# A change to a kernel

A Trainium2 kernel in raw Bass. Each change is traced through the code before it is run; then its result is given, and at the end why.

## The inputs

From the reference program:

~~~python
kernel_name = 'mk_lm_tower_d1_tok_ids512_r4_c87c1f'
~~~

The reference program's inputs, by name, type and shape:

~~~text
x: int32 [2, 2048]
L0_tok_W: float32 [128, 50257]
L0_tok_b: float32 [128]
L0_attn_w_qkv: float32 [128, 384]
L0_attn_w_out: float32 [128, 128]
L0_attn_b_out: float32 [128]
L0_attn_norm_g: float32 [1, 8, 1, 1]
L0_attn_norm_b: float32 [1, 8, 1, 1]
L0_ffn_ln_g: float32 [128]
L0_ffn_ln_b: float32 [128]
L0_ffn_Wq: float32 [128, 128]
L0_ffn_Wk: float32 [128, 128]
L0_ffn_Wv: float32 [128, 128]
L0_ffn_Wo: float32 [128, 128]
L0_ffn_qn_g: float32 [64]
L0_ffn_kn_g: float32 [64]
L0_ffn_gate_W: float32 [128, 8]
L0_ffn_gate_b: float32 [8]
L0_ffn_W1: float32 [8, 128, 512]
L0_ffn_b1: float32 [8, 512]
L0_ffn_W2: float32 [8, 512, 128]
L0_ffn_b2: float32 [8, 128]
~~~

## The kernel

This version passes the check below. Parts that the changes do not touch are left out, as marked.

~~~python
from contextlib import ExitStack
import numpy as np
import concourse.bass as bass
from concourse import mybir
F32 = mybir.dt.float32
F16 = mybir.dt.float16
I32 = mybir.dt.int32
ALU = mybir.AluOpType
ACT = mybir.ActivationFunctionType
AX = mybir.AxisListType.X
P = 128
B, N, D = 2, 2048, 128
NT = N // P
T = B * NT
HA, DA = 8, 16
HS, DS = 2, 64
E, FF = 8, 512
FT = FF // P
NQ = N // 512
CH = 512
LN_EPS = 1e-5
DOT_EPS = 1e-8 * D
L2_EPS = 1e-12
NEG = -60000.0
WS = 64.0
VW = 2 * DS + 1
C_ID, C_U, C_L, C_LAST, C_BLK, C_HEAD, C_INV, C_POS = 0, 128, 256, 384, 512, 640, 648, 664
C_END = C_POS + NT * D
R_TB, R_BO, R_GB, R_NG, R_NB = 0, 128, 256, 264, 272
R_END = 280
K_LG, K_LB, K_QG, K_KG, K_B1 = 0, 1, 2, 3, 4
K_END = K_B1 + E * FT
def tower(nc, ids, emb_rows, consts, consts16, rows, cols, w_qkv, w_out, w_sm, w_o, w_gate, w12_rows, b2, out):
    with ExitStack() as ctx:
        def sb(name, shape, dt=F32):
            return ctx.enter_context(nc.sbuf_tensor(name, shape, dt))
        def sem(name):
            return ctx.enter_context(nc.semaphore(name))
        cst = sb("cst", [P, C_END])
        c16 = sb("c16", [P, 3 * P], F16)
        row = sb("row", [P, R_END])
        col = sb("col", [P, K_END])
# ... lines 43 to 55 left out
        h_all = sb("h_all", [P, T, D])
        khl = sb("khl", [P, HS, B * N], F16)
        kh1 = sb("kh1", [DS + 1, HS, B * N], F16)
        qhh = sb("qhh", [P, HS, B * N], F16)
        ql = sb("ql", [DS + 1, HS, B * N], F16)
        v16 = sb("v16", [P, T, HS, VW], F16)
        y2 = sb("y2", [P, B * N])
        yhi = y2[:, 0:B * N // 2].bitcast(F16)
        ylo = y2[:, B * N // 2:].bitcast(F16)
        arena = sb("arena", [P, 2 * E * FF])
        w12 = arena[:].bitcast(F16).rearrange("p (w z d) -> p w z d", z=2, d=D)
        ident = cst[:, C_ID:C_ID + P]
        upper = cst[:, C_U:C_U + P]
# ... lines 69 to 74 left out
        neg_qk = c16[:, P:2 * P]
        neg_kq = c16[:, 2 * P:3 * P]
        taken = [0]
        def early(*dims):
            n = int(np.prod(dims))
            piece = arena[:, taken[0]:taken[0] + n]
            taken[0] += n
            assert taken[0] <= 2 * E * FF
            names_ = "abcd"[:len(dims)]
            return piece if len(dims) == 1 else piece.rearrange(
                f"p ({' '.join(names_)}) -> p {' '.join(names_)}", **dict(zip(names_[1:], dims[1:])))
        xn = [early(B, D) for i in range(2)]
        xnT = [early(B, P) for i in range(2)]
        xsT = [early(B, P) for i in range(2)]
        qkT = [early(2, B, P) for i in range(2)]
        qkv = [early(B, 3, D) for i in range(2)]
        hb = [early(B, D) for i in range(2)]
        prod = early(B, 2, D)
        ao = early(B, D)
        ao2 = early(B, D)
        aoT = early(B, P)
        xall = [early(B, 4, D) for i in range(2)]
        st6 = sb("st6", [P, B, 6])
        mv = [sb(f"mv{i}", [P, B, 2]) for i in range(2)]
        rs = [sb(f"rs{i}", [P, B]) for i in range(2)]
        x0 = sb("x0", [P, B])
        sg = sb("sg", [P, B, 2, D])
        ab = sb("ab", [P, B, 2, HA])
        sm = sb("sm", [P, 8, B, HA])
        blkbuf = y2[:, 0:B * HA * P].rearrange("p (b h j) -> p b h j", b=B, h=HA)
        dtm = y2[:, B * HA * P:].rearrange("p (b h j) -> p b h j", b=B, h=HA)
        sq = sb("sq", [P, B, HA, P])
        st2 = sb("st2", [P, 2, B, 6])
        mv2 = [sb(f"mv2{i}", [P, B, 2]) for i in range(2)]
        rr = [sb(f"rr{i}", [P, 4, B]) for i in range(2)]
        x2 = [sb(f"x2{i}", [P, B, D]) for i in range(2)]
        hxT = [sb(f"hxT{i}", [P, B, P]) for i in range(2)]
        qk2 = sb("qk2", [P, B, 4 * DS])
        ss = sb("ss", [P, 2, 3, B * 4])
        qkn = sb("qkn", [P, B, 4, 2, DS])
        mx = sb("mx", [P, 4, NQ])
        mpad = sb("mpad", [P, HS, 4, DS + 1], F16)
        p32 = sb("p32", [P, 3, CH])
        phi = sb("phi", [P, 4, CH], F16)
        plo = sb("plo", [P, 4, CH], F16)
        mall = sb("mall", [P, 4])
        rl = sb("rl", [P, 4])
        och = sb("och", [P, 4, D])
        gt = sb("gt", [P, 4, 4, E])
        gl = sb("gl", [P, 4, 4])
        gT = sb("gT", [E, CH])
        sqf = sq[:].rearrange("p b h j -> p (b h j)")
        stage = [sqf[:, 0:512], sqf[:, 512:1024]]
        scaled = [sqf[:, 1024:1536], sqf[:, 1536:2048]]
        oT, y32 = scaled
        hid = cst[:, C_POS:C_POS + 4 * CH].rearrange("p (u t) -> p u t", u=4)
        hhi = sqf[:, 0:2 * CH].bitcast(F16).rearrange("p (u t) -> p u t", u=4)
        hlo = sqf[:, 2 * CH:4 * CH].bitcast(F16).rearrange("p (u t) -> p u t", u=4)
        gs = sb("gs", [P, B * NQ, 4, E])
        ps = ctx.enter_context(nc.psum_tensor("ps", [P, 8, 512], F32))
        names = """load_c load_w load_s load_stage load_stage1 split_done gathered0 gathered1 gathered setup
            stats veps rstd hb_ready xn_ready xnT_ps xnT_sb x0_link xsT_sb qkT_ps qkT_sb qkv_ps qkv_sb
            blk_ready dt_ps dt_sb sq_ready state_ps sg_ready x_ps var_ready r_ready gr_ready grmu_ready
            coef ao_ready aoT_ps aoT_sb pr_ps h1_ready attn0 attnT0_ps attnT0_sb front_link core_link direct_link
            pos_ready stats2 st2_link rr_link rr_ready x2_ready x2T_ps hxT_sb qkv2_ps sqqk ss_ready rn_link rn_ready
            qkn_ready vhi_ready vlo_ready qkd_ps hi_ready lo_ready kh1_ready
            sm_ps sm_used max_link mneg mrow_ps mrow_sb s_ps p_ready plo_pool plo_dve scaled_ready pv_done o_link o_used
            oT_ps oT_sb y_ps yhi_ready ylo_ready lg_ps lg_link lg_ready eg_ready gate_ready gT_ps gT_sb b2_ps h2_ready
            split_link hid_ps hid_ready hhi_ready hlo_even hlo_odd l2_link x_sb v_link ao_link w2_done eo_used stored"""
        S = {name: sem(name) for name in names.split()}
        NPIECE = 2 * E * FF // 512
        STAGED = ["load_stage", "load_stage1"]
        RING = 4
        QB = [1, 5]
        MB = [2, 3, 5]
        HBANK = [0, 1, 4, 5]
        NEXP = B * NQ * E
        ds = bass.ds
        block = ctx.enter_context(nc.Block())
        @block.sync
        def _(sp):
            sp.dma_start(idx[:], ids).then_inc(S["load_c"], 16)
            sp.dma_start(row[:], rows).then_inc(S["load_w"], 16)
            sp.dma_start(cst[:], consts).then_inc(S["load_w"], 16)
            sp.dma_start(wqkv[:].rearrange("p a d -> p (a d)"), w_qkv).then_inc(S["load_w"], 16)
            sp.dma_start(col[:], cols).then_inc(S["load_w"], 16)
            sp.dma_start(wout[:], w_out).then_inc(S["load_w"], 16)
# ... lines 162 to 173 left out
            for c in range(NQ):
                with sp.Fori(0, B) as b:
                    sp.wait_ge(S["eo_used"], (2 * c + b + 1) * E * 4 + 8)
                    for r in range(4):
                        sp.dma_start(out[ds(b * N + c * CH + r * P, P), :],
                                     h_all[:, ds(8 * c + 2 * r + b, 1), :].rearrange("p a d -> p (a d)")
                                     ).then_inc(S["stored"], 16)
            sp.wait_ge(S["stored"], 16 * 4 * B * NQ)
        @block.gpsimd
        def _(pool):
            g = nc.gpsimd
            pool.wait_ge(S["load_c"], 16)
            def gather(t0, t1):
                for t in range(t0, t1):
                    g.indirect_dma_start(out=h_all[:, t, :], out_offset=None, in_=emb_rows,
                                         in_offset=bass.IndirectOffsetOnAxis(ap=idx[:, t:t + 1], axis=0)
                                         ).then_inc(S["gathered0" if t < B else "gathered1" if t < 8 else "gathered"], 16)
# ... lines 191 to 200 left out
            def front(c, par):
                pool.wait_ge(S["stats"], c + 1)
                g.tensor_tensor(rs[par][:], mv[par][:, :, 1], ln_eps, ALU.add).then_inc(S["veps"], 1)
                pool.wait_ge(S["veps"], c + 1)
                g.tensor_tensor(rs[par][:], rs[par][:], mhalf[:, 0:B], ALU.pow).then_inc(S["rstd"], 1)
            def out_bias(c, par, first=False):
                if not first:
                    pool.wait_ge(S["h1_ready"], c - 1)
                g.tensor_tensor(hb[par], h_all[:, ds(2 * c, 2), :],
                                row[:, R_BO:R_BO + D].unsqueeze(1).to_broadcast([P, B, D]),
                                ALU.add).then_inc(S["hb_ready"], 1)
            def shifted(c, par):
                pool.wait_ge(S["xnT_sb"], c + 1)
                g.tensor_tensor(xsT[par], xnT[par], x0[:].unsqueeze(2).to_broadcast([P, B, P]), ALU.subtract
                                ).then_inc(S["xsT_sb"], 1)
            def q_blocks(c, par, first=False):
                pool.wait_ge(S["qkT_sb"], c + 1)
                for b in range(B):
                    if not first:
                        pool.wait_ge(S["dt_ps"], 2 * c + b - 1)
                    g.tensor_tensor(blkbuf[:, b],
                                    qkT[par][:, 1 if first else 0, b, :].unsqueeze(1).to_broadcast([P, HA, P]),
                                    head.unsqueeze(2).to_broadcast([P, HA, P]), ALU.mult
                                    ).then_inc(S["blk_ready"], 1)
            def coefs(c):
                pool.wait_ge(S["var_ready"], c + 1)
                g.tensor_tensor(sm[:, 4], sm[:, 3], mhalf[:].rearrange("p (b h) -> p b h", b=B),
                                ALU.pow).then_inc(S["r_ready"], 1)
                pool.wait_ge(S["r_ready"], c + 1)
                g.tensor_tensor(sm[:, 5], sm[:, 4], row[:, R_NG:R_NG + HA].unsqueeze(1).to_broadcast([P, B, HA]),
                                ALU.mult).then_inc(S["gr_ready"], 1)
                pool.wait_ge(S["gr_ready"], c + 1)
                g.tensor_tensor(sm[:, 6], sm[:, 5], sm[:, 0], ALU.mult).then_inc(S["grmu_ready"], 1)
                pool.wait_ge(S["grmu_ready"], c + 1)
                g.tensor_tensor(sm[:, 7], row[:, R_NB:R_NB + HA].unsqueeze(1).to_broadcast([P, B, HA]), sm[:, 6],
                                ALU.subtract).then_inc(S["coef"], 1)
            front(0, 0)
            gather(9, 11)
# ... lines 239 to 278 left out
                a, b_, c_ = rr[par][:, 0], rr[par][:, 1], rr[par][:, 2]
                g.tensor_tensor(a, var, ln_eps, ALU.add).then_inc(S["rr_link"], 1)
                pool.wait_ge(S["rr_link"], k + 1)
                g.tensor_tensor(b_, a, mhalf[:, 0:B], ALU.pow).then_inc(S["rr_link"], 1)
                pool.wait_ge(S["rr_link"], k + 2)
                g.tensor_tensor(a, var, b_, ALU.mult).then_inc(S["rr_link"], 1)
                pool.wait_ge(S["rr_link"], k + 3)
                g.tensor_tensor(c_, a, b_, ALU.mult).then_inc(S["rr_link"], 1)
                pool.wait_ge(S["rr_link"], k + 4)
                g.tensor_tensor(c_, c_, ln_eps, ALU.add).then_inc(S["rr_link"], 1)
                pool.wait_ge(S["rr_link"], k + 5)
                g.tensor_tensor(a, c_, mhalf[:, 0:B], ALU.pow).then_inc(S["rn_link"], 1)
                pool.wait_ge(S["rn_link"], c + 1)
                g.tensor_tensor(rr[par][:, 3], a, b_, ALU.mult).then_inc(S["rr_ready"], 1)
            def l2_factors(c, par):
                pool.wait_ge(S["ss_ready"], c + 1)
                g.tensor_tensor(ss[:, par, 1], ss[:, par, 0], l2_eps, ALU.add).then_inc(S["l2_link"], 1)
                pool.wait_ge(S["l2_link"], c + 1)
                g.tensor_tensor(ss[:, par, 2], ss[:, par, 1], mhalf[:, 0:8], ALU.pow).then_inc(S["rn_ready"], 1)
            for i in range(3):
                both_norms(i, i % 2)
            l2_factors(0, 0)
            def weights_low(c, par):
                pool.wait_ge(S["scaled_ready"], c + 1)
                piece = w12[:, ds(c * 4, 4), :, :]
                g.tensor_tensor(piece[:, :, 1, :], scaled[par].rearrange("p (w d) -> p w d", d=D), piece[:, :, 0, :],
                                ALU.subtract).then_inc(S["split_done"], 1)
            def step_a2(c, par, left=3):
                if left >= 1:
                    l2_factors(c + 1, 1 - par)
                if left >= 3:
                    both_norms(c + 3, 1 - par)
                weights_low(c, par)
            with pool.Fori(0, NT - 5, 2) as c:
                for u in range(2):
                    step_a2(c + u, u)
            for c in range(NT - 4, NT):
                step_a2(c, c % 2, NT - 1 - c)
            for k in range(NSTEP + LAG + 5 * YGAP + 3):
                if k < NSTEP and on_pool(k):
                    lo = STEPS[k][2] * P
                    pool.wait_ge(S["p_ready"], k + 1)
                    if k >= 4:
                        pool.wait_ge(S["pv_done"], k - 3)
                    g.tensor_tensor(plo[:, k % 4, lo:], p32[:, k % 3, lo:], phi[:, k % 4, lo:], ALU.subtract
                                    ).then_inc(S["plo_pool"], 1)
                for m in range(B * NQ):
                    if k == YAT[m] + 2 * YGAP:
                        pool.wait_ge(S["yhi_ready"], m + 1)
                        g.tensor_tensor(ylo[:, m * CH:(m + 1) * CH], y32, yhi[:, m * CH:(m + 1) * CH],
                                        ALU.subtract).then_inc(S["ylo_ready"], 1)
            with pool.Fori(0, NEXP) as n:
                for f in range(0, FT, 2):
                    pool.wait_ge(S["hhi_ready"], n * FT + f + 1)
                    pool.wait_ge(S["w2_done"], n * FT + f + 1)
                    g.tensor_tensor(hlo[:, f], hid[:, f], hhi[:, f], ALU.subtract).then_inc(S["hlo_even"], 1)
        @block.scalar
        def _(act):
            a = nc.scalar
            def front(c, par):
                act.wait_ge(S["xnT_ps"], c + 1)
                a.copy(xnT[par].rearrange("p b t -> p (b t)"), ps[:, 0, 0:B * P]).then_inc(S["xnT_sb"], 1)
                queries_keys(c, par)
            def queries_keys(c, par, read=False):
                act.wait_ge(S["qkT_ps"], c + 1)
                a.copy(qkT[par].rearrange("p a b t -> p (a b t)"), ps[:, 1, :]).then_inc(S["qkT_sb"], 1)
                if read:
                    act.wait_ge(S["var_ready"], c - 1)
                for b in range(B):
                    act.wait_ge(S["qkv_ps"], 2 * c + b + 1)
                    a.copy(qkv[par][:, b].rearrange("p a d -> p (a d)"), ps[:, 2, 0:3 * D]).then_inc(S["qkv_sb"], 1)
            def sums_out(c, cur, first=False):
                act.wait_ge(S["x_ps"], 2 * c + 2)
                if not first:
                    act.wait_ge(S["ao_ready"], c)
                if first:
                    a.copy(xall[cur][:, :, 0:2, :], ps[:, 5:7, 0:2 * D].rearrange("p b (a d) -> p b a d", d=D))
                    a.copy(xall[cur][:, :, 3, :], ps[:, 5:7, 3 * D:]).then_inc(S["x_sb"], 1)
                else:
                    a.copy(xall[cur].rearrange("p b a d -> p b (a d)"), ps[:, 5:7, :]).then_inc(S["x_sb"], 1)
            def ao_out(c):
                act.wait_ge(S["aoT_ps"], c + 1)
                a.copy(aoT.rearrange("p b t -> p (b t)"), ps[:, 0, B * P:]).then_inc(S["aoT_sb"], 1)
            a.preload_act_table(ACT.Exp)
            front(0, 0)
            front(1, 1)
            for b in range(B):
# ... lines 366 to 369 left out
            def step_a(c, nxt, more=True, first=False):
                if not first:
                    sums_out(c - 1, nxt)
                if more:
                    act.wait_ge(S["xnT_ps"], c + 2)
                    a.copy(xnT[nxt].rearrange("p b t -> p (b t)"), ps[:, 0, 0:B * P]).then_inc(S["xnT_sb"], 1)
                    queries_keys(c + 1, nxt, read=not first)
                ao_out(c - 1)
# ... lines 378 to 385 left out
            def normed_T(c, par):
                act.wait_ge(S["x2T_ps"], c + 1)
                a.activation(hxT[par][:].rearrange("p b t -> p (b t)"), ps[:, 0, 0:B * P],
                             ACT.Identity, bias=col[:, K_LB:K_LB + 1], scale=col[:, K_LG:K_LG + 1]
                             ).then_inc(S["hxT_sb"], 1)
            def squares(c, par, first=False):
                act.wait_ge(S["qkv2_ps"], c + 1)
                if not first:
                    act.wait_ge(S["ss_ready"], c)
                a.activation(qk2[:], ps[:, QB[par]:QB[par] + B, 0:2 * D], ACT.Square).then_inc(S["sqqk"], 1)
                a.copy(v16[:, ds(2 * c, B), :, 0:DS],
                       ps[:, QB[par]:QB[par] + B, 2 * D:3 * D].rearrange("p b (h d) -> p b h d", h=HS)).then_inc(S["vhi_ready"], 1)
            def high_qk(c):
                for b in range(B):
                    act.wait_ge(S["qkd_ps"], 2 * c + b + 1)
                    at = ds(b * N + c * P, P)
                    a.activation(qhh[:, :, at], ps[:, 3 + b, 0:2 * P].rearrange("p (h t) -> p h t", h=HS),
                                 ACT.Copy, scale=qkg8[:])
                    a.activation(kh1[0:DS, :, at], ps[0:DS, 3 + b, 2 * P:4 * P].rearrange("p (h t) -> p h t", h=HS),
                                 ACT.Copy, scale=col[0:DS, K_KG:K_KG + 1])
                    a.activation(khl[:, :, at], ps[:, 3 + b, 2 * P:4 * P].rearrange("p (h t) -> p h t", h=HS),
                                 ACT.Copy, scale=col[:, K_KG:K_KG + 1]).then_inc(S["hi_ready"], 1)
            def weights_high(c, par):
                act.wait_ge(S[STAGED[par]], 8 * (c - par) + 16)
                act.wait_ge(S["split_done"], c + 1)
                st = stage[par].rearrange("p (w d) -> p w d", d=D)
                a.activation(w12[:, ds(c * 4, 4), 0, :], st, ACT.Copy, scale=WS)
                a.activation(scaled[par], stage[par], ACT.Copy, scale=WS).then_inc(S["scaled_ready"], 1)
            act.wait_ge(S["h1_ready"], NT)
            normed_T(0, 0)
            normed_T(1, 1)
            squares(0, 0, first=True)
            def step_a2(c, par, left=3):
                if left >= 1:
                    squares(c + 1, 1 - par)
                high_qk(c)
                if left >= 2:
                    normed_T(c + 2, par)
                weights_high(c, par)
            with act.Fori(0, NT - 5, 2) as c:
                for u in range(2):
                    step_a2(c + u, u)
            for c in range(NT - 4, NT):
                step_a2(c, c % 2, NT - 1 - c)
            def max_row(it):
                c, b, h = ITEMS[it]
                act.wait_ge(S["mrow_ps"], it + 1)
                a.copy(ql[DS:DS + 1, h, b * N + c * CH:b * N + (c + 1) * CH], ps[DS:DS + 1, 4, :]
                       ).then_inc(S["mrow_sb"], 1)
            max_row(0)
            for k in range(NSTEP + LAG + 5 * YGAP + 3):
                if k < NSTEP:
                    it, kt, r0, diag = STEPS[k]
                    lo = r0 * P
                    act.wait_ge(S["s_ps"], k + 1)
                    if k >= 3:
                        act.wait_ge(S[low_sem(k - 3)], low_count(k - 3))
                    if k >= 4:
                        act.wait_ge(S["pv_done"], k - 3)
                    a.activation(p32[:, k % 3, lo:], ps[:, k % 2, lo:], ACT.Exp)
                    a.activation(phi[:, k % 4, lo:], ps[:, k % 2, lo:], ACT.Exp).then_inc(S["p_ready"], 1)
                    if k + 2 in FIRST:
                        max_row(FIRST.index(k + 2))
                for m in range(B * NQ):
                    j = (k - YAT[m]) / YGAP
                    if j == 1:
                        act.wait_ge(S["oT_ps"], m + 1)
                        a.copy(oT, ps[:, 4, :]).then_inc(S["oT_sb"], 1)
                    if j == 2:
                        act.wait_ge(S["y_ps"], m + 1)
                        if m:
                            act.wait_ge(S["ylo_ready"], m)
                        a.copy(y32, ps[:, 4, :])
                        a.copy(yhi[:, m * CH:(m + 1) * CH], ps[:, 4, :]).then_inc(S["yhi_ready"], 1)
                    if j == 3:
                        act.wait_ge(S["lg_ready"], m + 1)
                        a.activation(gt[:, 1], gt[:, 0], ACT.Exp).then_inc(S["eg_ready"], 1)
                    if j == 4:
                        act.wait_ge(S["gT_ps"], m + 1)
                        a.copy(gT[:], ps[0:E, 4, :]).then_inc(S["gT_sb"], 1)
            a.preload_act_table(ACT.Gelu_apprx_tanh)
            with act.Fori(0, NEXP) as n:
                for f in range(FT):
                    act.wait_ge(S["hid_ps"], n * FT + f + 1)
                    act.wait_ge(S["hlo_even" if f % 2 == 0 else "hlo_odd"], 2 * n + f // 2 + 1)
                    a.activation(hid[:, f], ps[:, HBANK[f], :], ACT.Gelu_apprx_tanh,
                                 bias=col[:, ds(K_B1 + (n % E) * FT + f, 1)], scale=1.0 / WS
                                 ).then_inc(S["hid_ready"], 1)
        @block.vector
        def _(dve):
            v = nc.vector
            for i, (name, size) in enumerate([("hid_ready", RING), ("w2_done", RING), ("hlo_even", 2), ("hlo_odd", 2),
                                              ("eo_used", 8), ("qkn_ready", 1), ("lo_ready", 1), ("vlo_ready", 1),
                                              ("split_done", 2)]):
                v.memset(credit[:, i:i + 1], 0.0).then_inc(S[name], size)
            v.memset(kh1[DS:DS + 1, :, :], 1.0).then_inc(S["pos_ready"], 1)
            dve.wait_ge(S["load_w"], 80)
            v.tensor_scalar(qkg8[:], col[:, K_QG:K_QG + 1], float(DS) ** 0.5, None, ALU.mult).then_inc(S["pos_ready"], 1)
            v.tensor_tensor(pos, pos, row[:, R_TB:R_TB + D].unsqueeze(1).to_broadcast([P, NT, D]),
                            ALU.add).then_inc(S["pos_ready"], 1)
            dve.wait_ge(S["pos_ready"], 3)
            def embed(c, par):
                h = h_all[:, ds(2 * c, 2), :]
# ... lines 489 to 500 left out
            def normed(c, par):
                dve.wait_ge(S["rstd"], c + 1)
                dve.wait_ge(S["stats"], c + 1)
                for b in range(B):
                    last = v.tensor_scalar(xn[par][:, b], h_all[:, ds(2 * c + b, 1), :].rearrange("p a d -> p (a d)"),
                                           mv[par][:, b, 0:1], rs[par][:, b:b + 1], ALU.subtract, ALU.mult)
                last.then_inc(S["xn_ready"], 1)
            def state_out(c):
                dve.wait_ge(S["state_ps"], 2 * c + B)
                for b in range(B):
                    v.tensor_tensor(sg[:, b], ps[:, 7, b * 2 * D:(b + 1) * 2 * D].rearrange("p (a d) -> p a d", d=D),
                                    blk.unsqueeze(1).to_broadcast([P, 2, D]), ALU.mult).then_inc(S["sg_ready"], 1)
            def h1_out(c, par):
                dve.wait_ge(S["pr_ps"], c + 1)
                dve.wait_ge(S["hb_ready"], c + 1)
                v.tensor_tensor(h_all[:, ds(2 * c, 2), :], ps[:, 0, B * P:].rearrange("p (b d) -> p b d", b=B),
                                hb[par], ALU.add).then_inc(S["h1_ready"], 1)
# ... lines 518 to 529 left out
            def link(ins):
                nonlocal links
                links += 1
                ins.then_inc(S["direct_link"], 1)
                dve.wait_ge(S["direct_link"], links)
# ... lines 535 to 540 left out
            for b in range(B):
                dve.wait_ge(S["dt_sb"], b + 1)
                link(v.tensor_reduce(sm[:, 1, b], dtm[:, b], AX, ALU.add))
                link(v.tensor_scalar(sm[:, 0, b], sm[:, 1, b], inv0, None, ALU.mult))
                link(v.tensor_tensor(sq[:, b], dtm[:, b], sm[:, 0, b].unsqueeze(2).to_broadcast([P, HA, P]), ALU.subtract))
                v.tensor_tensor(dtm[:, b], sq[:, b], low_h, ALU.mult).then_inc(S["attn0"], 1)
                dve.wait_ge(S["attn0"], b + 1)
# ... lines 548 to 566 left out
            def variances(c, cur):
# ... lines 568 to 581 left out
                dve.wait_ge(S["core_link"], k + 4)
                v.scalar_tensor_tensor(sm[:, 1], ab[:, :, 1], inv, sm[:, 2].rearrange("p b h -> p b h"), ALU.mult, ALU.subtract
                                       ).then_inc(S["v_link"], 1)
                dve.wait_ge(S["v_link"], c)
# ... lines 586 to 614 left out
            def stats2(c, par):
                for b in range(B):
                    last = v.bn_stats(st2[:, par, b], h_all[:, ds(2 * c + b, 1), :].rearrange("p a d -> p (a d)"))
                last.then_inc(S["st2_link"], 1)
                dve.wait_ge(S["st2_link"], c + 1)
                v.memset(credit[:, 13:14], 0.0)
                for b in range(B):
                    last = v.bn_aggr(mv2[par][:, b], st2[:, par, b])
                last.then_inc(S["stats2"], 1)
            def normed2(c, par):
                dve.wait_ge(S["rr_ready"], c + 1)
                for b in range(B):
                    last = v.tensor_scalar(x2[par][:, b], h_all[:, ds(2 * c + b, 1), :].rearrange("p a d -> p (a d)"),
                                           mv2[par][:, b, 0:1], rr[par][:, 3, b:b + 1], ALU.subtract, ALU.mult)
                last.then_inc(S["x2_ready"], 1)
            def sum_squares(c, par):
                dve.wait_ge(S["sqqk"], c + 1)
                v.tensor_reduce(ss[:, par, 0], qk2[:].rearrange("p b (g e) -> p (b g) e", e=DS), AX, ALU.add
                                ).then_inc(S["ss_ready"], 1)
            def low_v(c, par):
                dve.wait_ge(S["vhi_ready"], c + 1)
                v.tensor_tensor(v16[:, ds(2 * c, B), :, DS + 1:],
                                ps[:, QB[par]:QB[par] + B, 2 * D:3 * D].rearrange("p b (h e) -> p b h e", h=HS),
                                v16[:, ds(2 * c, B), :, 0:DS], ALU.subtract).then_inc(S["vlo_ready"], 1)
            def unit_qk(c, par):
                dve.wait_ge(S["rn_ready"], c + 1)
                for b in range(B):
                    v.tensor_tensor(qkn[:, b], ps[:, QB[par] + b, 0:2 * D].rearrange("p (g e) -> p g e", e=DS)
                                    .unsqueeze(2).to_broadcast([P, 4, 2, DS]),
                                    ss[:, par, 2, 4 * b:4 * b + 4].unsqueeze(2).unsqueeze(3)
                                    .to_broadcast([P, 4, 2, DS]), ALU.mult).then_inc(S["qkn_ready"], 1)
            def low_qk(c):
                for b in range(B):
                    at = ds(b * N + c * P, P)
                    dve.wait_ge(S["hi_ready"], 2 * c + b + 1)
                    v.scalar_tensor_tensor(ql[0:DS, :, at], ps[0:DS, 3 + b, 0:2 * P].rearrange("p (h t) -> p h t", h=HS),
                                           qkg8[0:DS], qhh[0:DS, :, at], ALU.mult, ALU.subtract)
                    v.scalar_tensor_tensor(khl[DS:, :, at], ps[DS:, 3 + b, 2 * P:].rearrange("p (h t) -> p h t", h=HS),
                                           col[DS:, K_KG:K_KG + 1], khl[DS:, :, at], ALU.mult, ALU.subtract
                                           ).then_inc(S["lo_ready"], 1)
            dve.wait_ge(S["h1_ready"], NT)
# ... lines 656 to 662 left out
            def step_a2(c, par, left=3):
                unit_qk(c, par)
                if left >= 2:
                    normed2(c + 2, par)
                if left >= 1:
                    sum_squares(c + 1, 1 - par)
                if left >= 3:
                    stats2(c + 3, 1 - par)
                low_qk(c)
                if left >= 1:
                    low_v(c + 1, 1 - par)
            with dve.Fori(0, NT - 5, 2) as c:
                for u in range(2):
                    step_a2(c + u, u)
            for c in range(NT - 4, NT):
                step_a2(c, c % 2, NT - 1 - c)
            def row_max(it, part):
                r, kb, w, k = part
                dve.wait_ge(S["sm_ps"], k + 1)
                v.tensor_reduce(mx[:, r, kb:kb + 1], ps[:, MB[k % 3], 0:w], AX, ALU.max).then_inc(S["sm_used"], 1)
                c, _, h = ITEMS[it]
                if (r, kb) == (3, c):
                    dve.wait_ge(S["sm_used"], k + 1)
                    v.tensor_reduce(mall[:], mx[:, :, 0:c + 1], AX, ALU.max).then_inc(S["max_link"], 1)
                    dve.wait_ge(S["max_link"], it + 1)
                    if it >= HS:
                        dve.wait_ge(S["mrow_ps"], it - 1)
                    v.tensor_scalar(mpad[:, h, :, DS], mall[:], -1.0, None, ALU.mult).then_inc(S["mneg"], 1)
            def head_out(it):
                c, b, h = ITEMS[it]
                m = it // HS
                dve.wait_ge(S["pv_done"], (FIRST + [NSTEP])[it + 1])
                if h == 0 and m:
                    dve.wait_ge(S["oT_ps"], m)
                o = ps[:, 6 + it % 2, 0:4 * (DS + 1)].rearrange("p (r e) -> p r e", r=4)
                v.reciprocal(rl[:], o[:, :, DS]).then_inc(S["o_link"], 1)
                dve.wait_ge(S["o_link"], it + 1)
                v.tensor_tensor(och[:, :, h * DS:(h + 1) * DS], o[:, :, 0:DS],
                                rl[:].unsqueeze(2).to_broadcast([P, 4, DS]), ALU.mult).then_inc(S["o_used"], 1)
            for part in MPARTS[0]:
                row_max(0, part)
            for k in range(NSTEP + LAG + 5 * YGAP + 3):
                for it, part in MSLOT.get(k, ()):
                    row_max(it, part)
                if k < NSTEP and not on_pool(k):
                    lo = STEPS[k][2] * P
                    dve.wait_ge(S["p_ready"], k + 1)
                    if k >= 4:
                        dve.wait_ge(S["pv_done"], k - 3)
                    v.tensor_tensor(plo[:, k % 4, lo:], p32[:, k % 3, lo:], phi[:, k % 4, lo:], ALU.subtract
                                    ).then_inc(S["plo_dve"], 1)
                for it in range(len(ITEMS)):
                    if k == OAT[it]:
                        head_out(it)
                for m in range(B * NQ):
                    j = (k - YAT[m]) / YGAP
                    if j == 3:
                        dve.wait_ge(S["lg_ps"], m + 1)
                        v.tensor_tensor(gt[:, 2], ps[:, 4, 0:4 * E].rearrange("p (r e) -> p r e", e=E),
                                        row[:, R_GB:R_GB + E].unsqueeze(1).to_broadcast([P, 4, E]), ALU.add
                                        ).then_inc(S["lg_link"], 1)
                        dve.wait_ge(S["lg_link"], 5 * m + 1)
                        v.tensor_reduce(gl[:, 0], gt[:, 2], AX, ALU.max).then_inc(S["lg_link"], 1)
                        dve.wait_ge(S["lg_link"], 5 * m + 2)
                        v.tensor_tensor(gt[:, 0], gt[:, 2], gl[:, 0].unsqueeze(2).to_broadcast([P, 4, E]), ALU.subtract
                                        ).then_inc(S["lg_ready"], 1)
                    if j == 4:
                        dve.wait_ge(S["eg_ready"], m + 1)
                        v.tensor_reduce(gl[:, 1], gt[:, 1], AX, ALU.add).then_inc(S["lg_link"], 1)
                        dve.wait_ge(S["lg_link"], 5 * m + 3)
                        v.reciprocal(gl[:, 2], gl[:, 1]).then_inc(S["lg_link"], 1)
                        dve.wait_ge(S["lg_link"], 5 * m + 4)
                        if m:
                            dve.wait_ge(S["gT_ps"], m)
                        v.tensor_tensor(gt[:, 3], gt[:, 1], gl[:, 2].unsqueeze(2).to_broadcast([P, 4, E]), ALU.mult
                                        ).then_inc(S["gate_ready"], 1)
                        dve.wait_ge(S["gate_ready"], m + 1)
                        v.tensor_scalar(gs[:, m], gt[:, 3], 1.0 / WS, None, ALU.mult).then_inc(S["lg_link"], 1)
                    if j == 5:
                        dve.wait_ge(S["b2_ps"], m + 1)
                        hc = h_all[:, ds(8 * (m // 2) + m % 2, 4, step=2), :]
                        v.tensor_tensor(hc, ps[:, 4, :].rearrange("p (r d) -> p r d", r=4), hc, ALU.add
                                        ).then_inc(S["h2_ready"], 1)
            dve.wait_ge(S["h2_ready"], B * NQ)
            dve.wait_ge(S["lg_link"], 5 * B * NQ)
            dve.wait_ge(S["split_done"], 2 + NPIECE)
            def high_parts(n, f):
                s = n * FT + f
                dve.wait_ge(S["hid_ready"], s + 1 + RING)
                dve.wait_ge(S["w2_done"], s + 1)
                v.tensor_copy(hhi[:, f], hid[:, f]).then_inc(S["hhi_ready"], 1)
                if f % 2:
                    dve.wait_ge(S["hhi_ready"], s + 1)
                    v.tensor_tensor(hlo[:, f], hid[:, f], hhi[:, f], ALU.subtract).then_inc(S["hlo_odd"], 1)
            def add_expert(n, par):
                dve.wait_ge(S["w2_done"], n * FT + FT + RING)
                dve.wait_ge(S["eo_used"], n * 4 + 8)
                m = n // E
                for r in range(4):
                    hr = h_all[:, ds((m // 2) * 8 + m % 2 + 2 * r, 1), :].rearrange("p a d -> p (a d)")
                    v.scalar_tensor_tensor(hr, ps[:, 2 + par, r * D:(r + 1) * D],
                                           gs[:, ds(m, 1), r, ds(n % E, 1)].rearrange("p a e -> p (a e)"), hr,
                                           ALU.mult, ALU.add).then_inc(S["eo_used"], 1)
# ... lines 766 to 776 left out
        def _(pe):
            t_ = nc.tensor
            def mm(o, l, r, start=True, stop=True):
                return t_.matmul(o, l, r, start=start, stop=stop, skip_group_check=True)
            def xn_T(c, par, first=False):
                pe.wait_ge(S["xn_ready"], c + 1)
                if not first:
                    pe.wait_ge(S["xnT_sb"], c)
                    pe.wait_ge(S["h1_ready"], c - 2)
                for b in range(B):
                    last = t_.transpose(ps[:, 0, b * P:(b + 1) * P], xn[par][:, b], ident)
                last.then_inc(S["xnT_ps"], 1)
            def project(c, par, first=False):
                pe.wait_ge(S["xnT_sb"], c + 1)
                pe.wait_ge(S["xsT_sb"], c + 1)
                if not first:
                    pe.wait_ge(S["qkT_sb"], c)
                mm(ps[:, 1, 0:B * P], wqkv[:, 0], xnT[par].rearrange("p b t -> p (b t)"))
                mm(ps[:, 1, B * P:], wqkv[:, 1], xsT[par].rearrange("p b t -> p (b t)")).then_inc(S["qkT_ps"], 1)
            def project_rows(c, par, b, first=False):
                if not (first and b == 0):
                    pe.wait_ge(S["qkv_sb"], 2 * c + b)
                mm(ps[:, 2, 0:D], xnT[par][:, b], wqkv[:, 0])
                mm(ps[:, 2, 2 * D:3 * D], xnT[par][:, b], wqkv[:, 2])
                mm(ps[:, 2, D:2 * D], xsT[par][:, b], wqkv[:, 1]).then_inc(S["qkv_ps"], 1)
            def out_T(c):
                pe.wait_ge(S["ao_ready"], c + 1)
                for b in range(B):
                    last = t_.transpose(ps[:, 0, (B + b) * P:(B + b + 1) * P], ao[:, b], ident)
                last.then_inc(S["aoT_ps"], 1)
            def out_project(c):
                pe.wait_ge(S["aoT_sb"], c + 1)
                for b in range(B):
                    last = mm(ps[:, 0, (B + b) * P:(B + b + 1) * P], aoT[:, b], wout[:])
                last.then_inc(S["pr_ps"], 1)
            def sums(c, par, b, first=False):
                kv = qkv[par][:, b, 1:3, :].rearrange("p a d -> p (a d)")
                pe.wait_ge(S["qkv_sb"], 2 * c + b + 1)
                if not first:
                    pe.wait_ge(S["x_sb"], c)
                mm(ps[:, 5 + b, 0:2 * D], upper, kv, stop=first)
                if not first:
                    mm(ps[:, 5 + b, 0:2 * D], last_row, xall[1 - par][:, b, 0:2, :].rearrange("p a d -> p (a d)"), start=False)
                    pe.wait_ge(S["sg_ready"], 2 * c)
                    mm(ps[:, 5 + b, 2 * D:], qkT[par][:, 0, b], sg[:, b].rearrange("p a d -> p (a d)"), start=False)
                mm(ps[:, 7, b * 2 * D:(b + 1) * 2 * D], qkv[par][:, b, 1, :], kv, start=(first and b == 0)
                   ).then_inc(S["state_ps"], 1)
            pe.wait_ge(S["load_w"], 80)
# ... lines 825 to 855 left out
            def step_a(c, nxt, more=True, first=False):
                cur = 1 - nxt
                for b in range(B):
# ... lines 859 to 864 left out
                    sums(c, cur, b)
                    if more and b == 0:
                        xn_T(c + 1, nxt, first)
                if more:
# ... lines 869 to 892 left out
            def normed_T(c, par, first=False):
                pe.wait_ge(S["x2_ready"], c + 1)
                if not first:
                    pe.wait_ge(S["hxT_sb"], c)
                for b in range(B):
                    last = t_.transpose(ps[:, 0, b * P:(b + 1) * P], x2[par][:, b], ident)
                last.then_inc(S["x2T_ps"], 1)
            def project2(c, par, first=False):
                pe.wait_ge(S["hxT_sb"], c + 1)
                if not first:
                    pe.wait_ge(S["qkn_ready"], 2 * c - 1)
                    pe.wait_ge(S["vlo_ready"], c)
                for b in range(B):
                    last = mm(ps[:, QB[par] + b, 0:3 * D], hxT[par][:, b], wsm[:])
                last.then_inc(S["qkv2_ps"], 1)
            def unit_T(c):
                for b in range(B):
                    pe.wait_ge(S["qkn_ready"], 1 + 2 * c + b + 1)
                    pe.wait_ge(S["lo_ready"], 1 + 2 * c)
                    for i in range(4):
                        last = t_.transpose(ps[:, 3 + b, i * P:(i + 1) * P],
                                            qkn[:, b, i].rearrange("p z e -> p (z e)"), ident)
                    last.then_inc(S["qkd_ps"], 1)
# ... lines 916 to 919 left out
            def step_a2(c, par, left=3):
                if left >= 1:
                    project2(c + 1, 1 - par)
                unit_T(c)
                if left >= 2:
                    normed_T(c + 2, par)
# ... lines 926 to 934 left out
            def max_scores(it, part):
                c, b, h = ITEMS[it]
                r, kb, w, k = part
                q = b * N + c * CH + r * P
                if k >= 3:
                    pe.wait_ge(S["sm_used"], k - 2)
                last = mm(ps[:, MB[k % 3], 0:w], qhh[:, h, q:q + P], khl[:, h, b * N + kb * CH:b * N + kb * CH + w],
                          stop=kb < c)
                if kb == c:
                    last = mm(ps[:, MB[k % 3], w - P:w], ident16, neg_qk, start=False)
                last.then_inc(S["sm_ps"], 1)
            def max_row(it):
                nonlocal bank4
                h = ITEMS[it][2]
                if bank4:
                    pe.wait_ge(*bank4)
                pe.wait_ge(S["mneg"], it + 1)
                for r in range(4):
                    last = mm(ps[0:DS + 1, 4, r * P:(r + 1) * P], mpad[:, h, r], ident16)
                last.then_inc(S["mrow_ps"], 1)
                bank4 = S["mrow_sb"], it + 1
            def scores(k):
                it, kt, r0, diag = STEPS[k]
                c, b, h = ITEMS[it]
                if k in FIRST:
                    pe.wait_ge(S["mrow_sb"], it + 1)
                if k >= 2:
                    pe.wait_ge(S["p_ready"], k - 1)
                lo, at = r0 * P, b * N + kt * P
                q0 = b * N + c * CH
                mm(ps[:, k % 2, lo:], khl[:, h, at:at + P], qhh[:, h, q0 + lo:q0 + CH], stop=False)
                last = mm(ps[:, k % 2, lo:], kh1[:, h, at:at + P], ql[:, h, q0 + lo:q0 + CH], start=False, stop=not diag)
                if diag:
                    last = mm(ps[:, k % 2, lo:lo + P], ident16, neg_kq, start=False)
                last.then_inc(S["s_ps"], 1)
            def values(k):
                it, kt, r0, diag = STEPS[k]
                c, b, h = ITEMS[it]
                first = k in FIRST
                pe.wait_ge(S[low_sem(k)], low_count(k))
                if first and it >= 2:
                    pe.wait_ge(S["o_used"], it - 1)
                vt = v16[:, 2 * kt + b, h, :]
                for r in range(r0, 4):
                    o = ps[:, 6 + it % 2, r * (DS + 1):(r + 1) * (DS + 1)]
                    mm(o, phi[:, k % 4, r * P:(r + 1) * P], vt[:, 0:DS + 1], start=first and r == 0)
                    mm(o[:, 0:DS], phi[:, k % 4, r * P:(r + 1) * P], vt[:, DS + 1:], start=False)
                    last = mm(o, plo[:, k % 4, r * P:(r + 1) * P], vt[:, 0:DS + 1], start=False)
                last.then_inc(S["pv_done"], 1)
            for part in MPARTS[0]:
                max_scores(0, part)
            max_row(0)
            for k in range(NSTEP + LAG + 5 * YGAP + 3):
                if k < NSTEP:
                    scores(k)
                    for it, part in MSLOT.get(k, ()):
                        max_scores(it, part)
                if LAG <= k < NSTEP + LAG:
                    values(k - LAG)
                if k + 2 in FIRST:
                    max_row(FIRST.index(k + 2))
                for m in range(B * NQ):
                    j = (k - YAT[m]) / YGAP
                    if j == 1:
                        pe.wait_ge(*bank4)
                        pe.wait_ge(S["o_used"], 2 * m + 2)
                        for r in range(4):
                            last = t_.transpose(ps[:, 4, r * P:(r + 1) * P], och[:, r], ident)
                        last.then_inc(S["oT_ps"], 1)
                        bank4 = S["oT_sb"], m + 1
                    if j == 2:
                        pe.wait_ge(*bank4)
                        pe.wait_ge(S["oT_sb"], m + 1)
                        mm(ps[:, 4, :], wo[:], oT).then_inc(S["y_ps"], 1)
                        bank4 = S["yhi_ready"], m + 1
                    if j == 3:
                        pe.wait_ge(*bank4)
                        pe.wait_ge(S["yhi_ready"], m + 1)
                        for r in range(4):
                            last = mm(ps[:, 4, r * E:(r + 1) * E], y32[:, r * P:(r + 1) * P], wgate[:])
                        last.then_inc(S["lg_ps"], 1)
                        bank4 = S["lg_ready"], m + 1
                    if j == 4:
                        pe.wait_ge(*bank4)
                        pe.wait_ge(S["gate_ready"], m + 1)
                        for r in range(4):
                            last = t_.transpose(ps[0:E, 4, r * P:(r + 1) * P], gt[:, 3, r], ident)
                        last.then_inc(S["gT_ps"], 1)
                        bank4 = S["gT_sb"], m + 1
                    if j == 5:
# ... lines 1025 to 1032 left out
            pe.wait_ge(S["h2_ready"], B * NQ)
            pe.wait_ge(S["p_ready"], NSTEP)
            def up(n, f):
                pe.wait_ge(S["hid_ready"], n * FT + f + 1)
                whi, wlo = (w12[:, ds((n % E) * FT + f, 1), z, :].rearrange("p a d -> p (a d)") for z in range(2))
                y = ds((n // E) * CH, CH)
                o = ps[:, HBANK[f], :]
                mm(o, whi, yhi[:, y], stop=False)
                mm(o, whi, ylo[:, y], start=False, stop=False)
                mm(o, wlo, yhi[:, y], start=False).then_inc(S["hid_ps"], 1)
            def down(n, f, par):
# ... lines 1044 to 1046 left out
                wi = E * FT + (n % E) * FT + f
                for r in range(4):
                    o = ps[:, 2 + par, r * D:(r + 1) * D]
                    hi, lo = hhi[:, f, r * P:(r + 1) * P], hlo[:, f, r * P:(r + 1) * P]
                    whi, wlo = (w12[:, ds(wi, 1), z, :].rearrange("p a d -> p (a d)") for z in range(2))
                    mm(o, hi, whi, start=(f == 0 and r == 0), stop=False)
                    mm(o, hi, wlo, start=False, stop=False)
                    last = mm(o, lo, whi, start=False, stop=f == FT - 1)
                last.then_inc(S["w2_done"], 1)
            def expert(n, par, more=True):
                for f in range(FT):
                    if f == 0:
                        up(n, FT - 1)
                    elif more:
                        up(n + 1, f - 1)
                    down(n, f, par)
            for f in range(FT - 1):
                up(0, f)
            with pe.Fori(0, NEXP - 3, 2) as n:
                for u in range(2):
                    expert(n + u, u)
            expert(NEXP - 2, 0)
            expert(NEXP - 1, 1, more=False)
def plan():
    items = [(c, b, h) for c in range(NQ) for b in range(B) for h in range(HS)]
    steps, first, mparts, mslot = [], [], [], {}
    k = 0
    for c, b, h in items:
        blocks = [(r, kb, CH if kb < c else (r + 1) * P) for kb in range(c + 1) for r in range(4)]
        mparts.append([(r, kb, w, k + i) for i, (r, kb, w) in enumerate(blocks)])
        k += len(blocks)
    for it, (c, b, h) in enumerate(items):
        first.append(len(steps))
        steps += [(it, 4 * c + d, d, True) for d in range(4)] + [(it, kt, 0, False) for kt in range(4 * c)]
        if it + 1 < len(items):
            span = 4 * c + 4 - 2
            for i, part in enumerate(mparts[it + 1]):
                mslot.setdefault(first[it] + i * span // len(mparts[it + 1]), []).append((it + 1, part))
    ends = first[1:] + [len(steps)]
    o_at = [e - 1 + LAG for e in ends]
    y_at = [o_at[it] for it in range(1, len(items), 2)]
    return items, steps, first, mparts, mslot, o_at, y_at
LAG = 3
YGAP = 2
ITEMS, STEPS, FIRST, MPARTS, MSLOT, OAT, YAT = plan()
NSTEP = len(STEPS)
def on_pool(k):
    return k % 3 != 2
def low_sem(k):
    return "plo_pool" if on_pool(k) else "plo_dve"
def low_count(k):
    return sum(on_pool(i) == on_pool(k) for i in range(k + 1))
def constants():
    c = np.zeros((P, C_END), np.float32)
    i = np.arange(P)
    c[:, C_ID:C_ID + P] = np.eye(P)
    c[:, C_U:C_U + P] = i[:, None] <= i[None, :]
    c[:, C_L:C_L + P] = i[:, None] >= i[None, :]
    c[P - 1, C_LAST:C_LAST + P] = 1.0
    c[:, C_BLK:C_BLK + P] = i[:, None] // DA == i[None, :] // DA
    c[:, C_HEAD:C_HEAD + HA] = i[:, None] // DA == np.arange(HA)[None, :]
    where = np.arange(NT)[None, :] * P + i[:, None] + 1
    c[:, C_INV:C_INV + NT] = 1.0 / where
    place = np.arange(1, N + 1, dtype=np.float32)[:, None]
    k = np.arange(D)
    exponent = (np.where(k % 2 == 0, k, k + 1).astype(np.float32) / np.float32(D)).astype(np.float32)
    angle = (place / np.power(np.float32(10000.0), exponent)).astype(np.float32)
    pe = np.where(k % 2 == 0, np.cos(angle), np.sin(angle)).astype(np.float32)
    c[:, C_POS:C_END] = pe.reshape(NT, P, D).transpose(1, 0, 2).reshape(P, NT * D)
    c16 = np.zeros((P, 3 * P), np.float16)
    c16[:, 0:P] = np.eye(P)
    c16[:, P:2 * P] = np.where(i[None, :] > i[:, None], NEG, 0.0)
    c16[:, 2 * P:] = np.where(i[:, None] > i[None, :], NEG, 0.0)
    return c, c16
def kernel(**inputs):
    import concourse.bacc as _bacc
    from concourse import mybir as _mybir
    from concourse.bass_utils import run_bass_kernel_spmd as _run
    a = {k: np.asarray(v) for k, v in inputs.items()}
    c, c16 = constants()
    rows = np.concatenate([a["L0_tok_b"], a["L0_attn_b_out"], a["L0_ffn_gate_b"],
                           a["L0_attn_norm_g"].reshape(-1), a["L0_attn_norm_b"].reshape(-1)])
    cols = np.concatenate([a["L0_ffn_ln_g"][:, None], a["L0_ffn_ln_b"][:, None],
                           np.tile(a["L0_ffn_qn_g"], 2)[:, None], np.tile(a["L0_ffn_kn_g"], 2)[:, None],
                           a["L0_ffn_b1"].reshape(E * FT, P).T], axis=1)
    arrays = {
# ... lines 1133 to 1147 left out
    args = [nc.dram_tensor(k, v.shape, _mybir.dt.from_np(v.dtype), kind="ExternalInput").ap()
            for k, v in arrays.items()]
    args.append(nc.dram_tensor("out", (B * N, D), F32, kind="ExternalOutput").ap())
# ... lines 1151 to 1154 left out
~~~

## The check

Each version is built for the chip and then run in the instruction-level simulator with its race detector on. The run must end, and the outputs must be finite and agree with the reference within bounds. A version can fail by a data race, a semaphore race, a deadlock, NaN or inf, wrong values, a read of memory that it has not written, or a refusal by the build. The simulator fills memory that was never written with NaN and refuses most reads of bytes that still belong to an earlier tile. The race detector takes semaphore waits and drains, with what follows from them, as order. Queue order serves between TensorE's matmuls and transposes, except in the row-tile case below; on another engine it does not order a compute instruction's write after an earlier compute instruction's read, whatever the distance. It also counts as data races, when nothing orders them, two engines on one PSUM bank and 32-partition quadrant, reads included; two matmuls from different row tiles of one tiling mode into one bank and quadrant; and two Pool instructions in which different Q7 cores both read or both write the same 16 partitions, the cores being counted from each operand's start partition. A wait on an engine's compute instruction covers its earlier compute instructions. Most reads of SBUF or PSUM bytes last written under another tensor's name are refused, padding included.

## Change 1, to the kernel above

~~~diff
--- before.py
+++ after.py
@@ -114,9 +114,9 @@
         qkn = sb("qkn", [P, B, 4, 2, DS])
         mx = sb("mx", [P, 4, NQ])
         mpad = sb("mpad", [P, HS, 4, DS + 1], F16)
-        p32 = sb("p32", [P, 3, CH])
-        phi = sb("phi", [P, 4, CH], F16)
-        plo = sb("plo", [P, 4, CH], F16)
+        p32 = sb("p32", [P, QR, CH])
+        phi = sb("phi", [P, PR, CH], F16)
+        plo = sb("plo", [P, PR, CH], F16)
         mall = sb("mall", [P, 4])
         rl = sb("rl", [P, 4])
         och = sb("och", [P, 4, D])
@@ -318,9 +318,9 @@
                 if k < NSTEP and on_pool(k):
                     lo = STEPS[k][2] * P
                     pool.wait_ge(S["p_ready"], k + 1)
-                    if k >= 4:
-                        pool.wait_ge(S["pv_done"], k - 3)
-                    g.tensor_tensor(plo[:, k % 4, lo:], p32[:, k % 3, lo:], phi[:, k % 4, lo:], ALU.subtract
+                    if k >= PR:
+                        pool.wait_ge(S["pv_done"], k - PR + 1)
+                    g.tensor_tensor(plo[:, k % PR, lo:], p32[:, k % QR, lo:], phi[:, k % PR, lo:], ALU.subtract
                                     ).then_inc(S["plo_pool"], 1)
                 for m in range(B * NQ):
                     if k == YAT[m] + 2 * YGAP:
@@ -438,12 +438,12 @@
                     it, kt, r0, diag = STEPS[k]
                     lo = r0 * P
                     act.wait_ge(S["s_ps"], k + 1)
-                    if k >= 3:
-                        act.wait_ge(S[low_sem(k - 3)], low_count(k - 3))
-                    if k >= 4:
-                        act.wait_ge(S["pv_done"], k - 3)
-                    a.activation(p32[:, k % 3, lo:], ps[:, k % 2, lo:], ACT.Exp)
-                    a.activation(phi[:, k % 4, lo:], ps[:, k % 2, lo:], ACT.Exp).then_inc(S["p_ready"], 1)
+                    if k >= QR:
+                        act.wait_ge(S[low_sem(k - QR)], low_count(k - QR))
+                    if k >= PR:
+                        act.wait_ge(S["pv_done"], k - PR + 1)
+                    a.activation(p32[:, k % QR, lo:], ps[:, k % 2, lo:], ACT.Exp)
+                    a.activation(phi[:, k % PR, lo:], ps[:, k % 2, lo:], ACT.Exp).then_inc(S["p_ready"], 1)
                     if k + 2 in FIRST:
                         max_row(FIRST.index(k + 2))
                 for m in range(B * NQ):
@@ -707,9 +707,9 @@
                 if k < NSTEP and not on_pool(k):
                     lo = STEPS[k][2] * P
                     dve.wait_ge(S["p_ready"], k + 1)
-                    if k >= 4:
-                        dve.wait_ge(S["pv_done"], k - 3)
-                    v.tensor_tensor(plo[:, k % 4, lo:], p32[:, k % 3, lo:], phi[:, k % 4, lo:], ALU.subtract
+                    if k >= PR:
+                        dve.wait_ge(S["pv_done"], k - PR + 1)
+                    v.tensor_tensor(plo[:, k % PR, lo:], p32[:, k % QR, lo:], phi[:, k % PR, lo:], ALU.subtract
                                     ).then_inc(S["plo_dve"], 1)
                 for it in range(len(ITEMS)):
                     if k == OAT[it]:
@@ -977,9 +977,9 @@
                 vt = v16[:, 2 * kt + b, h, :]
                 for r in range(r0, 4):
                     o = ps[:, 6 + it % 2, r * (DS + 1):(r + 1) * (DS + 1)]
-                    mm(o, phi[:, k % 4, r * P:(r + 1) * P], vt[:, 0:DS + 1], start=first and r == 0)
-                    mm(o[:, 0:DS], phi[:, k % 4, r * P:(r + 1) * P], vt[:, DS + 1:], start=False)
-                    last = mm(o, plo[:, k % 4, r * P:(r + 1) * P], vt[:, 0:DS + 1], start=False)
+                    mm(o, phi[:, k % PR, r * P:(r + 1) * P], vt[:, 0:DS + 1], start=first and r == 0)
+                    mm(o[:, 0:DS], phi[:, k % PR, r * P:(r + 1) * P], vt[:, DS + 1:], start=False)
+                    last = mm(o, plo[:, k % PR, r * P:(r + 1) * P], vt[:, 0:DS + 1], start=False)
                 last.then_inc(S["pv_done"], 1)
             for part in MPARTS[0]:
                 max_scores(0, part)
@@ -1086,8 +1086,9 @@
     o_at = [e - 1 + LAG for e in ends]
     y_at = [o_at[it] for it in range(1, len(items), 2)]
     return items, steps, first, mparts, mslot, o_at, y_at
+PR, QR = 5, 4
 LAG = 3
-YGAP = 2
+YGAP = 3
 ITEMS, STEPS, FIRST, MPARTS, MSLOT, OAT, YAT = plan()
 NSTEP = len(STEPS)
 def on_pool(k):
~~~

### Trace

1. The diff, in order.
 - Allocation: `p32` goes from 3 to QR=4 slots, `phi` and `plo` from 4 to PR=5.
 - Pool: slots become `k % PR` and `k % QR`; the wait is `pv_done >= k - PR + 1` for k>=5.
 - Scalar: the low-part wait is on step k-4, the `pv_done` wait on k-4; slots change likewise.
 - Vector: as Pool.
 - TensorE `values`: `phi` and `plo` slots become `k % PR`.
 - Constants: PR, QR = 5, 4; YGAP 2 to 3, which moves every `j` stage, Pool's `2 * YGAP` test and the loop bounds. Bank 4 and `oT`, `y32`, `gt`, `gT`, `och` are touched.

2. Space. Growth is 2048 + 1024 + 1024 = 4096 B per partition. Printed tensors before the change:
 - cst 10848, c16 768, row 1120, col 144, h_all 16384: 29264.
 - khl, kh1, qhh, ql 65536; v16 16512; y2 16384; arena 32768: 160464.
 - st6, mv, rs, x0 104; sg 2048; ab 128; sm 512; sq 8192: 171448.
 - st2, mv2, rr 192; x2, hxT, qk2 6144; ss 192; qkn 4096; mx 64; mpad 1040: 183176.
 - p32 6144, phi and plo 8192, mall and rl 32, och 2048, gt and gl 576, gT 2048, gs 1024: 203240.

 After the change this is 207336. The Trainium skill's SBUF page gives about 208 KiB usable, leaving about 5,500 B for the tensors in lines 43 to 55. Uses show `wqkv` 1536, `wsm` 1536, `wout` and `wo` 1024, `wgate` 32 and `idx` 128, 4256 B in all. Small scalars and probably 512 B for `b2` come on top, near 5 KB. It seems to fit with some hundreds of bytes left, but the total cannot be closed, since those lines and any padding are unseen.

3. Is `phi[k % 5]` overwritten while TensorE reads it? At k=5 Scalar waits `pv_done >= 1`, so `values(0)` is done; at k=82 it waits 78, covering `values(77)`, same slot 2; at k=159 it waits 155, covering `values(154)`, slot 4. The low-part reader of step k-5 finished before `values(k-5)`, through `pe.wait_ge(S[low_sem(k)], low_count(k))`. Closed.

4. Is `p32[k % 4]` reused too early? Step k=4 waits on `low_sem(0)`, plo_pool with count 1. Step k=6 waits on `low_sem(2)`, plo_dve count 1. Step k=9 waits on step 5, plo_dve count 2. The reader of each slot is exactly the step waited for. Closed.

5. `plo[k % 5]` may change writer: step 2 is Vector, step 7 is Pool. Pool at k=7 waits `pv_done >= 3`, so `values(2)` is done, and that waited for Vector's write. Both write-after-write and write-after-read are ordered.

6. Does a deadlock arise at the ring edge? Scalar at k needs `values(k-5)`, issued by TensorE at iteration k-2 with LAG=3. TensorE's `scores(k)` needs `p_ready >= k-1`, Scalar's step k-2. `values(k-3)` needs the low part of k-3, which needs `p_ready` k-2. All point backwards.

7. Did the removed `k >= 3` wait protect something else? `oT` is `scaled[0]`, which Pool's `weights_low` reads. Scalar first writes `oT` at k=13, after waits on `plo_pool` counts that began at k=4. Pool's completed low parts come after its `weights_low`, and a wait covers earlier instructions. Closed.

8. YGAP=3. Items take 4, 8, 12, 16 steps for c=0..3, NSTEP=160, and YAT = 10, 18, 34, 50, 74, 98, 130, 162. Chain m=0 now runs at 13, 16, 19, 22, 25 and chain m=1 at 21, 24, 27, 30, 33. Formerly j=5 of m=0 and j=1 of m=1 met at k=20, in order; now the chains truly interleave. Later gaps are at least 16 and the chain span is 15, so this is the only overlap. The last stage, at 177, lies inside the bound 181.

9. Bank 4 through the overlap, on TensorE:
 - k=19: m0 logits, `bank4 = lg_ready, 1`.
 - k=21: m1 transposes wait for that; then `oT_sb, 2`.
 - k=22: `max_row(5)` waits `oT_sb` 2 and sets `mrow_sb, 6`; m0 j=4 waits that and `gate_ready` 1; then `gT_sb, 1`.
 - k=24: m1 j=2 waits `gT_sb` 1 and `oT_sb` 2; then `yhi_ready, 2`.
 - k=25: m0 j=5, lines 1025 to 1032, is left out.
 - k=27: m1 j=3 waits its own `yhi_ready` 2 and whatever j=5 recorded.

 The tracker follows issue order, not m, so the interleave is covered in every printed stage. Whether j=5 begins with `pe.wait_ge(*bank4)` is unseen.

10. Data buffers in the overlap.
 - `oT`: Scalar writes m1 at k=21 after `oT_ps` 2, which follows the m0 reader at k=16 on TensorE.
 - `y32`: written at k=24 after `y_ps` 2, later than the m0 logits at k=19, and after `ylo_ready` 1, Pool's read.
 - `gT`: written at 22, read at 25, next written at 30 after `gT_ps` 2.
 - `gt`, `gl`: m0 uses 19 and 22, m1 uses 27 and 30. So the `lg_link` numbering `5 * m + 1`.. stays in order on Vector.

11. `och`: `head_out(2)` at k=14 waits `oT_ps` 1, issued at 13. `head_out(4)` at 26 waits `oT_ps` 2, issued at 21. No producer falls behind its consumer.

12. Deadlock in the overlap? `max_row(5)` at k=22 needs `mneg` 6; Vector's parts for item 5 lie in slots 16 to 21. Scalar does `max_row` and then the gT copy at 22, the same order as TensorE. Vector at 22 needs `eg_ready` 1, produced at 19. Pool at 24 needs `yhi_ready` 2, from Scalar at 24, which needs `y_ps` 2 and `ylo_ready` 1. At 30, 46, 110 and 142 `max_row` meets j=4, in the same order on both engines. No cycle.

13. Arithmetic order is unchanged: only slots and times move, and `(k - YAT[m]) / YGAP` equals its integer exactly at multiples of 3.

14. Weighing. No fault shows in the printed lines. The riskiest new access is m1's y matmul into bank 4 at k=24, amid m0's chain; `pe.wait_ge(*bank4)` with `gT_sb` 1 closes it. Remaining doubts are the tight space and the unseen j=5 lines. A pass is the forecast.

Verdict before the run: it passes the check (chance of passing: 82 in 100).

### Result

The version passed the check.

## Why change 1 passed

A near version was refused by the build:

~~~text
AssertionError: ran out of SBUF while allocating tensor gT (dt.float32[8, 512]); need 2048B, have 1280B (base=228064, top=229344)
  line 1152, in kernel: tower(nc, *args)
  line 125, in tower: gT = sb("gT", [E, CH])
  line 36, in sb: return ctx.enter_context(nc.sbuf_tensor(name, shape, dt))
~~~

From that version to this one:

~~~diff
--- before.py
+++ after.py
@@ -1087,6 +1087,6 @@
     y_at = [o_at[it] for it in range(1, len(items), 2)]
     return items, steps, first, mparts, mslot, o_at, y_at
-PR, QR = 6, 4
-LAG = 5
+PR, QR = 5, 4
+LAG = 3
 YGAP = 3
 ITEMS, STEPS, FIRST, MPARTS, MSLOT, OAT, YAT = plan()
~~~

The tightest place is SBUF space. `phi` and `plo` take `[P, PR, CH]` in F16, 1024 B per slot and partition each, and `p32` takes 2048 B per `QR` slot. The change adds 4096 B in all.

The line that keeps it right is `PR, QR = 5, 4`. The near version had `PR = 6`, which costs 2048 B more. Its allocation reached `gT` at base 228064 with top 229344: 1280 B left for the 2048 B that `gT = sb("gT", [E, CH])` asks for, since an 8-partition tensor still takes its bytes on every partition. With `PR = 5` the base is 226016. `gT` then ends at 228064 and `gs` (1024 B) at 229088, 256 B below the top. `LAG` sizes no tensor, so it plays no part in the refusal. The deciding rule, top minus base, comes from the message.

The rings hold in order because Scalar waits `pv_done` for `k - PR + 1` and `low_sem(k - QR)` before it reuses a slot. `YGAP = 3` makes the chains of m=0 and m=1 interleave in bank 4, and `pe.wait_ge(*bank4)` follows issue order there. The near version's run says nothing about either point, since it was never simulated.

The trace in hindsight. Step 2 came closest to the margin: its sum of 207336 B recounts exactly, and its "some hundreds of bytes left" is 256 B by the message. It rested on guessed sizes for the tensors of the left-out lines; the result settles that they fit. Steps 3 to 5 closed the rings, and steps 8 to 12 closed the overlap of the two chains. Step 9 left open whether the stage `j == 5` waits on `bank4`, and step 10's read of `gT` at 25 lies in those same unprinted lines. The pass shows no race found there in the simulator; a chip was not run.

To carry over. When a ring is deepened in a kernel near the SBUF limit, add up the bytes of every tensor through the last allocation, because one more slot in two F16 rings was enough for refusal here. When a stage gap grows, list which chains now interleave in the shared bank and check that the wait follows issue order.
